# A change to a kernel

A Trainium2 kernel in raw Bass. Each change is traced through the code before it is run; then its result is given, and at the end why.

## The inputs

From the reference program:

~~~python
kernel_name = 'mk_macaron_d1_jaxref_r8_1f7a91'
~~~

The reference program's inputs, by name, type and shape:

~~~text
L0_attn_x: float32 [1, 2048, 128]
L0_attn_in_proj_w: float32 [128, 288]
L0_attn_conv_w: float32 [4, 1, 288]
L0_attn_conv_b: float32 [288]
L0_attn_theta: float32 [1, 1, 32, 4, 4]
L0_attn_decay_slopes: float32 [28]
L0_attn_anchor_slopes: float32 [4]
L0_attn_score_scale: float32 [32]
L0_attn_deriv_logits: float32 [3]
L0_attn_norm_scale: float32 [32]
L0_attn_W_re: float32 [16, 4]
L0_attn_W_im: float32 [16, 4]
L0_attn_out_proj_w: float32 [128, 128]
L0_ffn_gate_w: float32 [8, 128]
L0_ffn_gate_b: float32 [8]
L0_ffn_w1: float32 [8, 512, 128]
L0_ffn_b1: float32 [8, 512]
L0_ffn_w2: float32 [8, 128, 512]
L0_ffn_b2: float32 [8, 128]
~~~

## The kernel

This version passes the check below. Parts that the changes do not touch are left out, as marked.

~~~python
from contextlib import ExitStack
import numpy as np
import concourse.bass as bass
from concourse import mybir
F32 = mybir.dt.float32
BF16 = mybir.dt.bfloat16
I32 = mybir.dt.int32
ALU = mybir.AluOpType
ACT = mybir.ActivationFunctionType
AX = mybir.AxisListType
P = 128
L = 2048
D = 128
NT = L // P
GT = 4
NG = NT // GT
CH = GT * P
E = 8
HID = 512
# ... lines 20 to 25 stand in the diff
ACT_M = (M, M, M, M)
A = 4
CK = 4
PAD = CK - 1
# ... lines 30 to 32 left out
ROUND = 12582912.0
ROUND_POS = 8388608.0
TWO_PI = float(np.nextafter(np.float32(2 * np.pi), np.float32(0)))
# ... lines 36 to 39 left out
        self.engine, self.semaphore, self.count = engine, semaphore, 0
    def did(self, instruction):
        self.count += 1
        instruction.then_inc(self.semaphore, 1)
    def wait(self):
        self.engine.wait_ge(self.semaphore, self.count)
    def then(self, instruction):
        self.did(instruction)
        self.wait()
def build(nc, x, gate_w, gate_b, w1, b1, w2, b2, in_w, conv_w, conv_b, theta, score_par, deriv,
          norm_scale, w_reim, out_w, out):
    with ExitStack() as ctx:
        def sb(name, shape, dt=F32):
            return ctx.enter_context(nc.sbuf_tensor(name, shape, dt))
        def pb(name, shape=(P, 512), dt=F32):
            return ctx.enter_context(nc.psum_tensor(name, list(shape), dt))
        def sem(name):
            return ctx.enter_context(nc.semaphore(name))
# ... lines 58 to 73 stand in the diff
        ns_sb = sb("ns_sb", [P, 2, M])
        wri_sb = sb("wri_sb", [P, 2, M, H])
# ... lines 76 to 81 left out
        ones_b = sb("ones_b", [P, P], BF16)
        rev_e = sb("rev_e", [P, E])
        ones_n = sb("ones_n", [P, P])
        pass_no = sb("pass_no", [P, NPASS])
# ... lines 86 to 88 left out
        half_pi = sb("half_pi", [P, 1])
# ... lines 90 to 96 left out
        rows = sb("rows", [P, NT, 2, D])
# ... lines 98 to 107 left out
        tok_i = sb("tok_i", [P, NT], I32)
# ... lines 109 to 118 stand in the diff
        pw = sx
        val = sb("val", [P, 2, CH])
        gate = sb("gate", [P, NG, CH])
        in_blk = val[:, :, :].rearrange("p i n -> p (i n)").bitcast(BF16)[:, 0:NT * 3 * NT].rearrange(
            "p (n i b) -> p n i b", i=3, b=NT)
        ub = sb("ub", [P, M, CH])
        vb = sb("vb", [P, M, CH])
# ... lines 126 to 143 stand in the diff
        p_t = pb("p_t")
        p_m = pb("p_m")
        p_a = pb("p_a")
        p_b = pb("p_b")
        p_c = pb("p_c")
# ... lines 149 to 155 stand in the diff
        p_hd = (p_y, p_x)
        unread = p_t
        p_turned = lambda q: (p_t, p_d, p_c, p_b)[q % NG] if q < 2 * NG or q == 3 * NG - 1 else p_t
        LOG = p_a[:, 0:P].rearrange("p (n e) -> p n e", e=E)
# ... lines 160 to 162 left out
        SUMS = p_m[:, 3 * P:4 * P]
# ... lines 164 to 167 left out
        s_w1 = sem("s_w1")
        s_w2 = sem("s_w2")
        s_b = sem("s_b")
# ... lines 171 to 180 left out
        th_ready = sem("th_ready")
# ... lines 182 to 185 left out
        rstd_ready = sem("rstd_ready")
# ... lines 187 to 191 left out
        lg_done = sem("lg_done")
# ... lines 193 to 198 stand in the diff
        tok_ready = sem("tok_ready")
# ... lines 200 to 202 left out
        h_done = sem("h_done")
        w1_ready = sem("w1_ready")
        hT_ready = sem("hT_ready")
        y_done = sem("y_done")
        xb_ready = sem("xb_ready")
# ... lines 208 to 215 left out
        zv_done = sem("zv_done")
        zg_done = sem("zg_done")
        pwp_done = sem("pwp_done")
        val_ready = sem("val_ready")
        gate_ready = sem("gate_ready")
        ua_ready = sem("ua_ready")
        v_ready = sem("v_ready")
# ... lines 223 to 225 left out
        r_ready = sem("r_ready")
        abs_ready = sem("abs_ready")
        sin_ready = sem("sin_ready")
        cos_ready = sem("cos_ready")
        g_ready = sem("g_ready")
        im_ready = sem("im_ready")
        re_ready = sem("re_ready")
        re_sums = sem("re_sums")
        im_sums = sem("im_sums")
        sums_ready = sem("sums_ready")
# ... lines 236 to 238 left out
        sq_ready = sem("sq_ready")
# ... lines 240 to 245 stand in the diff
        rsp_done = sem("rsp_done")
        yg_ready = sem("yg_ready")
        yt_ready = sem("yt_ready")
        o_done = sem("o_done")
# ... lines 250 to 255 stand in the diff
                by_v = sum(V_TILES) * f + sum(V_TILES[:g])
                engine.wait_ge(xn_ready, by_v + min(n + 1, V_TILES[g]))
                if n >= V_TILES[g]:
                    engine.wait_ge(xna_ready, GT * q - by_v + n + 1 - V_TILES[g])
            elif g == NG - 1:
                engine.wait_ge(xn_ready, 2 * sum(V_TILES) + n + 1)
# ... lines 262 to 265 left out
        def _(sp):
# ... lines 267 to 273 left out
            for dst, src in ((inw_sb[:, :], in_w),
# ... lines 275 to 277 left out
                             (th_sb[:, :], theta), (sp_sb[:, :], score_par),
                             (dl_sb[:, :], deriv.broadcast_to([P, 3])),
# ... lines 280 to 288 stand in the diff
                    if f == 0:
                        sp.wait_ge(s_x[g], 16)
                        xn_waits(sp, g, GT - 1)
                    else:
                        sp.wait_ge(x_ready, g + 1)
                        xn_waits(sp, 2 * NG + g, GT - 1)
# ... lines 295 to 304 left out
        def _(pool):
# ... lines 306 to 321 left out
            steps.did(g_.memset(xT[:, 0:PAD], 0.0))
# ... lines 323 to 329 stand in the diff
            steps.did(g_.iota(tile_no[:, :], pattern=[[1, NT]], base=0, channel_multiplier=0, allow_small_or_imprecise_dtypes=True))
            g_.iota(head_i[:, :], pattern=[[0, 1]], base=0, channel_multiplier=1).then_inc(const_ready, 1)
# ... lines 332 to 349 left out
            for c in range(NG):
                e = expand[K * c:K * (c + 1), :]
                steps.then(g_.affine_select(out=e, in_=e, compare_op=ALU.is_ge, fill=0.0, base=0, pattern=[[1, P]], channel_multiplier=-H))
# ... lines 353 to 358 stand in the diff
                pool.wait_ge(slot_ready, f + 1)
                col = lambda ap: ap.rearrange("p (n a) -> p n a", a=1).broadcast_to([P, NT, NT])
                g_.tensor_tensor(in_blk[:, :, 0, :], in_blk[:, :, 2, :], col(tile_no[:, :]), ALU.mult).then_inc(in_blk_ready, 1)
            def passes(f):
                dst = (x1_rows, out)[f]
# ... lines 364 to 378 left out
            def polynomial(c):
                x_c = val[:, c % 2, :]
                pool.wait_ge(val_ready, c + 1)
                if c == 0:
                    pool.wait_ge(dmix_ready, 1)
                if c >= 2:
                    pool.wait_ge(g_ready, c - 1)
# ... lines 386 to 406 stand in the diff
        @block.scalar
        def _(act):
            def normalise(f):
                act.wait_ge(rstd_ready, f + 1)
# ... lines 411 to 413 left out
                for g in range(NG):
                    for n in range(GT * g + V_TILES[g], GT * (g + 1)):
                        nc.scalar.activation(xn[:, n, :], xr[:, n, :], ACT.Identity, scale=ln[:, 6, n:n + 1],
                                             bias=ln[:, 3, n:n + 1]).then_inc(xna_ready, 1)
            def expand_rs(c):
                act.wait_ge(root_ready, c + 1)
                if c >= 1:
                    act.wait_ge(rsp_done, c)
# ... lines 422 to 434 stand in the diff
                                         bias=ln[:, 3, n:n + 1]).then_inc(xna_ready, 1)
            def to_free(q):
                g = q % NG
                act.wait_ge(xt_done, q + 1)
                nc.scalar.copy(xT[:, PAD + CH * g:PAD + CH * (g + 1)], p_turned(q)[:, :]).then_inc(xT_ready, 1)
# ... lines 440 to 443 left out
            def roots(f):
                act.wait_ge(var_ready, f + 1)
                nc.scalar.activation(ln[:, 6, :], ln[:, 7, :], ACT.Sqrt).then_inc(sd_ready, 1)
            def time_weights():
                act.wait_ge(pre_dve, 1)
                nc.scalar.activation(ln1[:, 1:2], ln1[:, 0:1], ACT.Exp, scale=-1.0).then_inc(pre_act, 1)
                act.wait_ge(pre_dve, 2)
                nc.scalar.activation(dl_sb[:, :], dl_sb[:, :], ACT.Exp).then_inc(pre_act, 1)
                act.wait_ge(pre_dve, 3)
                nc.scalar.activation(tw[:, :], pos[:, :], ACT.Exp, scale=ln1[:, 0:1]).then_inc(pre_act, 1)
            act.wait_ge(ones_ready, 1)
            nc.scalar.activation(spare[:, :], ones_b[:, 0:1], ACT.Sqrt)
            roots(0)
            normalise(0)
            to_free(0)
            to_free(1)
            act.wait_ge(lgT_done, 1)
            nc.scalar.copy(sx[:, :], p_x[:, :]).then_inc(lgT_ready, 1)
            tokens_in_block(0)
            def passes(f):
                p0, x0 = NPASS * f, NT * f
# ... lines 465 to 488 stand in the diff
                    act.wait_ge(poly_ready, c - 1)
                    act.wait_ge(ua_ready, sum(ACT_M[:c - 1]))
                nc.scalar.activation(val[:, c % 2, :], p_a[:, :], ACT.Identity, bias=cbv_sb[:, 0:1]).then_inc(val_ready, 1)
            def score_copy():
                act.wait_ge(s_done, 1)
                nc.scalar.copy(zs[:, 0:PAD], p_y[:, 0:PAD]).then_inc(zs_ready, 1)
                nc.scalar.copy(zs[:, PAD:PAD + CH], p_x[:, :]).then_inc(zs_ready, 1)
            def score_exp():
                act.wait_ge(sx_ready, 1)
                nc.scalar.activation(sx[:, :], sx[:, :], ACT.Exp).then_inc(ex_ready, 1)
            def gates(c):
                act.wait_ge(zg_done, c + 1)
# ... lines 501 to 526 stand in the diff
            def real_squares(c):
                if c >= 1:
                    act.wait_ge(parts_done, c)
                act.wait_ge(re_sums, M * (c + 1))
                nc.scalar.activation(sq[:, 0:M, :], num[:, 0:M, :], ACT.Square).then_inc(sq_ready, 1)
            def imag_squares(c):
                act.wait_ge(im_sums, M * (c + 1))
                nc.scalar.activation(sq[:, M:2 * M, :], num[:, M:2 * M, :], ACT.Square).then_inc(sq_ready, 1)
            def folded_squares(c):
                act.wait_ge(parts_done, c + 1)
                if c >= 1:
                    act.wait_ge(sq_done, c)
                nc.scalar.copy(parts[:, :], p_m[:, :]).then_inc(parts_ready, 1)
            passes(0)
            time_weights()
            nc.scalar.activation(spare[:, :], ones_b[:, 0:1], ACT.Sqrt)
            roots(1)
            normalise(1)
# ... lines 545 to 587 stand in the diff
            passes(1)
        @block.tensor
        def _(pe):
            mm = nc.tensor.matmul
            def keep_warm(n):
                ones = ones_b[:, :].rearrange("p (a n) -> p a n", a=1).broadcast_to([P, GT, P])
                for _ in range(n):
                    mm(p_b[:, :], ones_b[:, :], ones, start=True, stop=True)
            def turn(q):
                if 2 * NG < q < 3 * NG - 1:
                    pe.wait_ge(xT_ready, q - NG)
                for n in range(GT):
                    xn_waits(pe, q, n)
                    last = nc.tensor.transpose(p_turned(q)[:, P * n:P * (n + 1)], xn[:, GT * (q % NG) + n, :], ident[:, :])
                last.then_inc(xt_done, 1)
# ... lines 603 to 636 left out
            def slot_tokens(f):
                pe.wait_ge(in_blk_ready, 2 * (f + 1))
                for n in range(NT):
                    if n % (NT // 2) == 0:
                        pe.wait_ge(in_slot_ready, 2 * f + n // (NT // 2) + 1)
                    last = mm(p_c[:, 0:2 * NT], in_slot[:, :, n], in_blk[:, n, 0:2, :].rearrange("p i b -> p (i b)"),
                              start=(n == 0), stop=(n == NT - 1))
                last.then_inc(inv_done, 1)
            def passes(f):
                p0, x0 = NPASS * f, NT * f
# ... lines 647 to 661 stand in the diff
                    pe.wait_ge(hT_ready, p0 + i + 1)
                    if p0 + i >= 2:
                        pe.wait_ge(yb_ready, p0 + i - 1)
                    for j in range(HC):
                        last = mm(p_ys[i % 2][:, 0:P], hT[:, i % 2, P * j:P * (j + 1)],
                                  w2_sb[:, bass.ds(e, 1), j, :].rearrange("p a d -> p (a d)"),
# ... lines 668 to 692 stand in the diff
                    last = mm(p_a[:, :], cw_sb[:, j, 0:D], xT[:, CH * c + j:CH * c + j + CH], start=(j == 0), stop=(j == CK - 1))
                last.then_inc(zv_done, 1)
            def project_gates(c):
                if c >= 1:
                    pe.wait_ge(gate_ready, c)
                for j in range(CK):
                    last = mm(p_b[:, :], cw_sb[:, j, D:2 * D], xT[:, CH * c + j:CH * c + j + CH], start=(j == 0), stop=(j == CK - 1))
                last.then_inc(zg_done, 1)
            def spread(dst, src):
                return nc.tensor.transpose(dst, src.rearrange("p k h -> p (k h)"), ident[:, :])
            def weights(c):
                pe.wait_ge(pw_ready, 1)
                if c >= 1:
                    pe.wait_ge(g_ready, c)
                rows_c = slice(K * c, K * (c + 1))
                mm(p_c[:, :], expand[rows_c, :], pw[rows_c, :], start=True, stop=True).then_inc(pwp_done, 1)
# ... lines 709 to 726 left out
            def square_sums(c):
                pe.wait_ge(parts_ready, c + 1)
                for n in range(GT):
                    last = mm(SUMS[:, K * n:K * (n + 1)], parts[:, P * n:P * (n + 1)], fold[:, :], start=True, stop=True)
                last.then_inc(sq_done, 1)
# ... lines 732 to 739 left out
            def head(c, i):
                if i < M:
                    pe.wait_ge(re_sums, M * c + i + 1)
                else:
                    pe.wait_ge(im_sums, M * c + i - M + 1)
                return mm(p_hd[c % 2][:, :], wbd_sb[:, i, :, :].rearrange("p k h -> p (k h)"), num[:, i, :],
                          start=(i == 0), stop=(i == 2 * M - 1))
            def real_heads(c):
                if c >= 2:
                    pe.wait_ge(yt_ready, c - 1)
# ... lines 750 to 760 stand in the diff
                pe.wait_ge(yt_ready, c + 1)
                if c >= 1:
                    pe.wait_ge(x_ready, c)
                for n in range(GT):
                    last = mm(p_d[:, P * n:P * (n + 1)], ygt_of(c)[:, P * n:P * (n + 1)], ow_sb[:, :], start=True, stop=True)
# ... lines 766 to 770 left out
            for q in range(NG):
# ... lines 772 to 834 stand in the diff
        @block.vector
        def _(dve):
            steps, roots = Steps(dve, dve_step), Steps(dve, root_ready)
            v = nc.vector
            ts, tt, stt = v.tensor_scalar, v.tensor_tensor, v.scalar_tensor_tensor
            def over(ap, n):
                return ap.rearrange("p (a m) -> p a m", a=1).broadcast_to([ap.shape[0], n, ap.shape[1]])
# ... lines 842 to 880 left out
            def route(f):
# ... lines 882 to 912 left out
                steps.then(tt(past[:, :, :], each(pass_no[:, :], CUTS), over(cut8[:, 2, :], NPASS), ALU.is_ge))
                steps.then(v.tensor_reduce(pass_f[:, 0, :], past[:, :, :], AX.X, ALU.add))
# ... lines 915 to 922 stand in the diff
                steps.then(tt(past[:, :, :], each(pass_f[:, 2, :], CUTS), over(cuts, NPASS), ALU.is_ge))
                steps.then(v.tensor_reduce(pass_f[:, 3, :], past[:, :, :], AX.X, ALU.add))
                steps.then(tt(maskh[:, :], pass_f[:, 3, :], pass_f[:, 0, :], ALU.is_equal))
                steps.then(ts(maskh[:, :], maskh[:, :], 0.5, None, ALU.mult))
# ... lines 927 to 951 stand in the diff
                    dve.wait_ge(xb_ready, p0 + min(i + 2, NPASS))
                    if i == NPASS - 1:
                        dve.wait_ge(yb_ready, p0 + i)
# ... lines 955 to 970 stand in the diff
                dve.wait_ge(const_ready, 1)
                ts(ln1[:, 0:1].bitcast(I32), slope.bitcast(I32), 0x7FFFFFFF, None, ALU.bitwise_and).then_inc(pre_dve, 1)
                steps.then(v.tensor_reduce(dmix[:, 0:1], dl_sb[:, :], AX.X, ALU.max))
                ts(dl_sb[:, :], dl_sb[:, :], dmix[:, 0:1], None, ALU.subtract).then_inc(pre_dve, 1)
# ... lines 975 to 1003 left out
            def score_weights():
# ... lines 1005 to 1010 left out
                ts(sx[:, :], sx[:, :], 20.0, None, ALU.min).then_inc(sx_ready, 1)
            def time_weights():
                dve.wait_ge(ex_ready, 1)
# ... lines 1014 to 1021 stand in the diff
                if c >= 1:
# ... lines 1023 to 1051 stand in the diff
                tt(xr[:, t, :], xr[:, t, :], p_d[:, :].rearrange("p (n d) -> p n d", d=D), ALU.add).then_inc(x_ready, 1)
            def group_stats(c):
                dve.wait_ge(x_ready, c + 1)
                row_stats(GT * c, GT)
            def invert_sums(c):
# ... lines 1057 to 1063 stand in the diff
                v.reciprocal(ln[:, 7, at], ln[:, 5, at]).then_inc(var_ready, 1)
            def shifts(i, n0, nt):
                at = slice(n0, n0 + nt)
                dve.wait_ge(sd_ready, 2 + i + 1)
# ... lines 1068 to 1074 stand in the diff
            def gate_heads(c):
                dve.wait_ge(w_done, c + 1)
                dve.wait_ge(gate_ready, c + 1)
# ... lines 1078 to 1084 left out
            def to_free(q):
                g = q % NG
                dve.wait_ge(xt_done, q + 1)
                v.tensor_copy(xT[:, PAD + CH * g:PAD + CH * (g + 1)], p_turned(q)[:, :]).then_inc(xTv_ready, 1)
# ... lines 1089 to 1097 left out
            norm(1)
# ... lines 1099 to 1131 stand in the diff
            norm_last()
# ... lines 1133 to 1169 left out
~~~

## The check

Each version is built for the chip and then run in the instruction-level simulator with its race detector on. The run must end, and the outputs must be finite and agree with the reference within bounds. A version can fail by a data race, a semaphore race, a deadlock, NaN or inf, wrong values, a read of memory that it has not written, or a refusal by the build. The simulator fills memory that was never written with NaN and refuses most reads of bytes that still belong to an earlier tile.

## Change 1, to the kernel above

~~~diff
--- before.py
+++ after.py
@@ -20,6 +20,8 @@
 HC = HID // P
 CUTS = E - 1
 NPASS = NT + CUTS
+FEW = 8
+WID = HID + HC + D
 K = 32
 H = D // K
 M = 4
@@ -58,16 +60,16 @@
         pairs = nc.dram_tensor("pairs", (L, 2 * D), F32, kind="Internal").ap()
         x1_rows = nc.dram_tensor("x1_rows", (L, D), F32, kind="Internal").ap()
         pairs_v = pairs.rearrange("(n p) (i d) -> p n i d", p=P, i=2)
-        w1_sb = sb("w1_sb", [P, E, HID])
+        w1_sb = sb("w1_sb", [P, E, WID])
         w2_sb = sb("w2_sb", [P, E, HC, D])
         b1_sb = sb("b1_sb", [P, E, HC])
-        b2_sb = sb("b2_sb", [P, E, D])
         gw_sb = sb("gw_sb", [P, K])
         gb_sb = sb("gb_sb", [P, E])
         inw_sb = sb("inw_sb", [P, TOTAL])
         cw_sb = sb("cw_sb", [P, CK, 2 * D])
         cbv_sb = sb("cbv_sb", [P, 2])
         th_sb = sb("th_sb", [P, M])
+        thb_sb = sb("thb_sb", [P, M])
         sp_sb = sb("sp_sb", [P, CK + 3])
         dl_sb = sb("dl_sb", [P, 3])
         dmix = sb("dmix", [P, 8])
@@ -109,10 +111,10 @@
         past = sb("past", [P, NPASS, CUTS])
         pass_f = sb("pass_f", [P, 4, NPASS])
         maskh = sb("maskh", [P, NPASS])
-        exp_i = sb("exp_i", [P, NPASS], I32)
-        blk_i = sb("blk_i", [P, NPASS], I32)
+        exp_i = sb("exp_i", [P, NPASS + 1], I32)
+        blk_i = sb("blk_i", [P, NPASS + 1], I32)
         xT = sb("xT", [P, PAD + L])
-        w1_now = sb("w1_now", [P, 2, HID])
+        w1_now = sb("w1_now", [P, 3, WID])
         hT = sb("hT", [P, 2, HID])
         zs = sb("zs", [P, PAD + CH])
         sx = sb("sx", [P, CH])
@@ -126,18 +128,17 @@
         sn = rows[:, NT // 2:NT, :, :].rearrange("p n i d -> p (n i d)").rearrange("p (m t) -> p m t", m=M)
         cs = sb("cs", [P, M, CH])
         ga = sb("ga", [P, 2, CH])
-        g_sb = w1_now[:, 1, :]
+        g_sb = w1_now[:, 2, 0:CH]
         den = sb("den", [P, CH])
         pos = den
         earlier = sb("earlier", [P, P])
         imb = sb("imb", [P, M, CH])
         xsT = imb[:, :, :].rearrange("p m (g t) -> p (m g) t", t=P)
         num = sb("num", [P, 2 * M, CH])
-        carry = sb("carry", [P, 2 * M, 1])
+        spare = sb("spare", [P, 1])
         sq = sb("sq", [P, 2 * M, CH])
         sums_inv = sb("sums_inv", [P, P])
         parts = sb("parts", [P, CH])
-        spare = sb("spare", [P, 1])
         rs = rows[:, 0:2, :, :].rearrange("p r i (k h) -> p (r i) k h", h=H)
         ln1 = sb("ln1", [P, 5])
         slope = sp_sb[:, CK + 2:CK + 3]
@@ -149,7 +150,7 @@
         p_d = pb("p_d")
         p_y = pb("p_y")
         p_x = pb("p_x")
-        in_slot = w1_now[:, :, :].rearrange("p i n -> p (i n)").bitcast(BF16).rearrange("p (s n) -> p s n", n=NT)
+        in_slot = w1_now[:, :, :].rearrange("p i n -> p (i n)")[:, 0:P * NT // 2].bitcast(BF16).rearrange("p (s n) -> p s n", n=NT)
         INV = p_c[:, 0:2 * NT].rearrange("p (i b) -> p i b", b=NT)
         p_h = (p_a, p_b)
         p_xs, p_ys = (p_x, p_t), (p_y, p_m)
@@ -193,6 +194,7 @@
         oh_ready = sem("oh_ready")
         rank_done = sem("rank_done")
         slot_ready = sem("slot_ready")
+        b1_ready = sem("b1_ready")
         in_blk_ready = sem("in_blk_ready")
         in_slot_ready = sem("in_slot_ready")
         inv_done = sem("inv_done")
@@ -240,6 +242,7 @@
         var_ready = sem("var_ready")
         sd_ready = sem("sd_ready")
         w_done = sem("w_done")
+        w_real = sem("w_real")
         sq_done = sem("sq_done")
         root_ready = sem("root_ready")
         rs_ready = sem("rs_ready")
@@ -250,6 +253,11 @@
         dve_step = sem("dve_step")
         pool_step = sem("pool_step")
         N_SMALL = 10 * 16
+        def numbers(engine, table, i, top):
+            _, values = nc.values_load_multi_w_load_instructions(
+                table[0:1, i:min(i + FEW, NPASS)], engines=(engine,), min_val=0, max_val=top,
+                skip_runtime_bounds_check_because="the pass tables are counts of comparisons, between 0 and their limit by construction")
+            return list(values)
         def xn_waits(engine, q, n):
             f, g = divmod(q, NG)
             if f < 2:
@@ -280,9 +288,9 @@
                              (ns_sb[:, :, :], norm_scale), (wri_sb[:, :, :, :], w_reim),
                              (ow_sb[:, :], out_w)):
                 sp.dma_start(dst, src).then_inc(s_small, 16)
-            sp.dma_start(w1_sb[:, :, :], w1).then_inc(s_w1, 16)
+            sp.dma_start(w1_sb[:, :, 0:HID], w1).then_inc(s_w1, 16)
             sp.dma_start(b1_sb[:, :, :], b1).then_inc(s_b, 16)
-            sp.dma_start(b2_sb[:, :, :].rearrange("p e d -> p (e d)"), b2.broadcast_to([P, E * D])).then_inc(s_b, 16)
+            sp.dma_start(w1_sb[:, :, HID + HC:WID], b2.rearrange("a (e d) -> a e d", e=E).broadcast_to([P, E, D])).then_inc(s_b, 16)
             def store_pairs(f):
                 for g in range(NG):
                     t = slice(GT * g, GT * (g + 1))
@@ -323,7 +331,6 @@
             steps.did(g_.memset(ones_n[:, :], 1.0))
             steps.did(g_.memset(half_pi[:, :], float(np.pi / 2)))
             steps.did(g_.memset(round_c[:, :], ROUND))
-            steps.did(g_.memset(carry[:, :, :], 0.0))
             steps.did(g_.iota(rev_e[:, :], pattern=[[-1, E]], base=E, channel_multiplier=0, allow_small_or_imprecise_dtypes=True))
             steps.did(g_.iota(pass_no[:, :], pattern=[[1, NPASS]], base=0, channel_multiplier=0, allow_small_or_imprecise_dtypes=True))
             steps.did(g_.iota(tok_no[:, :], pattern=[[0, 1]], base=0, channel_multiplier=1, allow_small_or_imprecise_dtypes=True))
@@ -353,6 +360,8 @@
                 steps.then(g_.affine_select(out=e, in_=e, compare_op=ALU.is_ge, fill=0.0, base=H - 1, pattern=[[-1, P]], channel_multiplier=H))
             pool.wait_ge(s_small, N_SMALL)
             g_.tensor_scalar(th_sb[:, :], th_sb[:, :], float(1 / (2 * np.pi)), 0.0, ALU.mult, ALU.add).then_inc(th_ready, 1)
+            pool.wait_ge(th_ready, 1)
+            g_.tensor_scalar(thb_sb[:, :], th_sb[:, :], cbv_sb[:, 0:1], 0.0, ALU.mult, ALU.add).then_inc(th_ready, 1)
             g_.tensor_tensor(wri_sb[:, :, :, :], wri_sb[:, :, :, :],
                              ns_sb[:, :, :].rearrange("p r (m a) -> p r m a", a=1).broadcast_to([P, 2, M, H]), ALU.mult).then_inc(wri_ready, 1)
             def token_blocks(f):
@@ -386,21 +395,41 @@
                 ga_c = ga[:, c % 2, :]
                 steps.then(g_.tensor_scalar(ga_c, x_c, dmix[:, 6:7], dmix[:, 4:5], ALU.mult, ALU.add))
                 g_.tensor_tensor(ga_c, ga_c, x_c, ALU.mult).then_inc(poly_ready, 1)
+            def phases(c):
+                pool.wait_ge(val_ready, c + 1)
+                pool.wait_ge(r_ready, M + c - 1)
+                for m in range(M):
+                    g_.tensor_scalar(ub[:, m, :], val[:, c % 2, :], th_sb[:, m:m + 1], 0.0, ALU.mult, ALU.add).then_inc(ua_ready, 1)
+            def times_envelope(dst, src):
+                return g_.tensor_tensor(dst[:, :, :], src[:, :, :],
+                                        g_sb.rearrange("p (a m) -> p a m", a=1).broadcast_to([P, M, CH]), ALU.mult)
+            def real(c):
+                pool.wait_ge(cos_ready, c + 2)
+                pool.wait_ge(g_ready, c + 1)
+                times_envelope(cs, cs).then_inc(re_ready, 1)
             def imag(c):
                 pool.wait_ge(sin_ready, c + 1)
-                pool.wait_ge(re_ready, c + 1)
-                if c >= 1:
+                if c == 0:
+                    pool.wait_ge(re_ready, 2)
+                else:
                     pool.wait_ge(im_sums, M * c)
-                g_.tensor_tensor(imb[:, :, :], sn[:, :, :], g_sb.rearrange("p (a m) -> p a m", a=1).broadcast_to([P, M, CH]),
-                                 ALU.mult).then_inc(im_ready, 1)
+                times_envelope(imb, sn).then_inc(im_ready, 1)
             token_blocks(0)
+            pool.wait_ge(s_b, 32)
+            g_.tensor_copy(w1_sb[:, :, HID:HID + HC], b1_sb[:, :, :]).then_inc(b1_ready, 1)
             passes(0)
             polynomial(0)
+            imag(0)
             polynomial(1)
-            for c in range(NG):
+            for c in range(1, NG):
+                if c + 1 < NG:
+                    phases(c + 1)
+                if 2 <= c < NG - 1:
+                    polynomial(c + 1)
+                real(c)
+                if c == 1:
+                    polynomial(2)
                 imag(c)
-                if c + 2 < NG:
-                    polynomial(c + 2)
             token_blocks(1)
             passes(1)
             pool.wait_ge(s_scat, 16 * 2 * NT)
@@ -422,13 +451,15 @@
                 nc.scalar.activation(rs[:, :, :, :].rearrange("p n k h -> p (n k) h"),
                                      sums_inv[:, :].rearrange("p (m a) -> p m a", a=1).broadcast_to([P, P, H]),
                                      ACT.Sqrt, scale=1.0 / S_DIV).then_inc(rs_ready, 1)
+            def root_table():
+                nc.scalar.activation(spare[:, :], half_pi[:, :], ACT.Sqrt)
             def trig_table():
                 nc.scalar.activation(spare[:, :], half_pi[:, :], ACT.Sin)
             def group_roots(i, at):
                 act.wait_ge(var_ready, 2 + i + 1)
                 nc.scalar.activation(ln[:, 6, at], ln[:, 7, at], ACT.Sqrt).then_inc(sd_ready, 1)
             def normalise_group(g):
-                act.wait_ge(rstd_ready, 3 + g // 2)
+                act.wait_ge(rstd_ready, 3 + g)
                 act.wait_ge(xt_done, 2 * NG)
                 for n in range(GT * g, GT * (g + 1)):
                     nc.scalar.activation(xn[:, n, :], xr[:, n, :], ACT.Identity, scale=ln[:, 6, n:n + 1],
@@ -465,24 +496,24 @@
                 def copy_x(b):
                     act.wait_ge(tx_done, x0 + b + 1)
                     nc.scalar.copy(xsT[:, b, :], p_xs[b % 2][:, 0:P]).then_inc(xsT_ready, 1)
-                def expert(i):
-                    return act.value_load(exp_i[0:1, i:i + 1], min_val=0, max_val=E - 1)
                 def copy_w1(i, e):
-                    if p0 + i >= 2:
-                        act.wait_ge(h_done, p0 + i - 1)
-                    nc.scalar.copy(w1_now[:, i % 2, :], w1_sb[:, bass.ds(e, 1), :].rearrange("p a h -> p (a h)")).then_inc(w1_ready, 1)
+                    if p0 + i >= 3:
+                        act.wait_ge(xb_ready, p0 + i - 2)
+                    nc.scalar.copy(w1_now[:, i % 3, :], w1_sb[:, bass.ds(e, 1), :].rearrange("p a h -> p (a h)")).then_inc(w1_ready, 1)
                 act.wait_ge(ids_ready, f + 1)
+                es = [e for i in range(0, NPASS, FEW) for e in numbers(mybir.EngineType.Activation, exp_i, i, E - 1)]
                 if f == 0:
                     act.wait_ge(s_w1, 16)
+                    act.wait_ge(s_b, 32)
+                    act.wait_ge(b1_ready, 1)
                 act.wait_ge(tok_ready, f + 1)
                 for i in range(NPASS):
-                    e = expert(i)
                     if i < 2:
-                        copy_w1(i, e)
+                        copy_w1(i, es[i])
                     if i < NT:
                         copy_x(i)
                     if i >= 2:
-                        copy_w1(i, e)
+                        copy_w1(i, es[i])
             def values(c):
                 act.wait_ge(zv_done, c + 1)
                 if c >= 2:
@@ -501,26 +532,38 @@
                 nc.scalar.activation(gate[:, c, :], p_b[:, :], ACT.Silu, bias=cbv_sb[:, 1:2]).then_inc(gate_ready, 1)
             def phases(c):
                 act.wait_ge(val_ready, c + 1)
-                if c >= 1:
-                    act.wait_ge(r_ready, c)
+                act.wait_ge(r_ready, M + c - 1)
                 act.wait_ge(th_ready, 1)
                 for m in range(M - ACT_M[c], M):
                     nc.scalar.activation(ub[:, m, :], val[:, c % 2, :], ACT.Identity, scale=th_sb[:, m:m + 1]).then_inc(ua_ready, 1)
+            def first_phases(m0):
+                act.wait_ge(zv_done, 1)
+                act.wait_ge(th_ready, 2)
+                for m in range(m0, m0 + 2):
+                    nc.scalar.activation(ub[:, m, :], p_a[:, :], ACT.Identity, scale=th_sb[:, m:m + 1],
+                                         bias=thb_sb[:, m:m + 1]).then_inc(ua_ready, 1)
+            def first_cosine(m0):
+                half = cs[:, m0:m0 + 2, :]
+                act.wait_ge(r_ready, m0 + 2)
+                nc.scalar.activation(half, vb[:, m0:m0 + 2, :], ACT.Abs).then_inc(abs_ready, 1)
+                act.wait_ge(abs_ready, m0 // 2 + 1)
+                nc.scalar.activation(half, half, ACT.Sin, scale=-TWO_PI, bias=half_pi[:, :]).then_inc(cos_ready, 1)
+            def first_sine():
+                act.wait_ge(r_ready, M)
+                nc.scalar.activation(sn[:, :, :], vb[:, :, :], ACT.Sin, scale=-TWO_PI).then_inc(sin_ready, 1)
             def round_phase(c):
                 act.wait_ge(ua_ready, sum(ACT_M[:c + 1]))
-                if c >= 1:
-                    act.wait_ge(sin_ready, c)
+                act.wait_ge(sin_ready, c)
                 nc.scalar.activation(vb[:, :, :], ub[:, :, :], ACT.Identity, bias=round_c[:, :]).then_inc(v_ready, 1)
-            def trig(c):
-                act.wait_ge(r_ready, c + 1)
-                if c >= 1:
-                    act.wait_ge(re_sums, M * c)
+            def cosine(c):
+                act.wait_ge(r_ready, M + c)
+                act.wait_ge(re_sums, M * c)
                 nc.scalar.activation(cs[:, :, :], vb[:, :, :], ACT.Abs).then_inc(abs_ready, 1)
-                if c >= 1:
-                    act.wait_ge(im_ready, c)
+                act.wait_ge(abs_ready, c + 2)
+                nc.scalar.activation(cs[:, :, :], cs[:, :, :], ACT.Sin, scale=-TWO_PI, bias=half_pi[:, :]).then_inc(cos_ready, 1)
+            def sine(c):
+                act.wait_ge(im_ready, c)
                 nc.scalar.activation(sn[:, :, :], vb[:, :, :], ACT.Sin, scale=-TWO_PI).then_inc(sin_ready, 1)
-                act.wait_ge(abs_ready, c + 1)
-                nc.scalar.activation(cs[:, :, :], cs[:, :, :], ACT.Sin, scale=-TWO_PI, bias=half_pi[:, :]).then_inc(cos_ready, 1)
             def den_squares():
                 act.wait_ge(den_ready, 1)
                 nc.scalar.activation(den[:, :], den[:, :], ACT.Square, scale=float(np.sqrt(EPS / S_DIV))).then_inc(den2_ready, 1)
@@ -545,43 +588,53 @@
             to_free(NG)
             to_free(NG + 1)
             nc.scalar.activation(spare[:, :], ones_b[:, 0:1], ACT.Exp)
+            score_copy()
             values(0)
-            score_copy()
-            phases(0)
-            round_phase(0)
+            first_phases(0)
             score_exp()
+            first_phases(2)
+            gates(0)
+            first_cosine(0)
+            first_cosine(2)
+            first_sine()
             values(1)
-            gates(0)
-            trig(0)
             phases(1)
             round_phase(1)
-            den_squares()
+            real_squares(0)
             values(2)
             gates(1)
-            for c in range(NG):
-                if c >= 1:
-                    expand_rs(c - 1)
-                if 1 <= c < NG - 1:
+            cosine(1)
+            sine(1)
+            den_squares()
+            imag_squares(0)
+            values(NG - 1)
+            round_phase(2)
+            for c in range(1, NG):
+                folded_squares(c - 1)
+                if c + 1 < NG:
+                    gates(c + 1)
+                root_table()
+                if c == NG - 1:
+                    group_roots(0, slice(0, GT))
+                expand_rs(c - 1)
+                if c + 1 < NG:
                     trig_table()
+                    cosine(c + 1)
+                else:
+                    normalise_group(0)
                 real_squares(c)
+                imag_squares(c)
                 if c + 1 < NG:
-                    trig(c + 1)
-                imag_squares(c)
-                if c + 3 < NG:
-                    values(c + 3)
-                if c + 2 < NG:
-                    phases(c + 2)
-                folded_squares(c)
+                    sine(c + 1)
                 if c + 2 < NG:
                     round_phase(c + 2)
-                    gates(c + 2)
-            group_roots(0, slice(0, 2 * GT))
+            to_free(2 * NG)
+            folded_squares(NG - 1)
             expand_rs(NG - 1)
-            normalise_group(0)
+            group_roots(1, slice(GT, 2 * GT))
             normalise_group(1)
-            to_free(2 * NG)
             to_free(2 * NG + 1)
-            group_roots(1, slice(2 * GT, NT))
+            group_roots(2, slice(2 * GT, NT))
             normalise_group(NG - 2)
             to_free(3 * NG - 2)
             tokens_in_block(1)
@@ -647,15 +700,11 @@
                 def turn_x(b):
                     pe.wait_ge(s_rows[b], 16 * (f + 1))
                     nc.tensor.transpose(p_xs[b % 2][:, 0:P], rows[:, b, 0, :], ident[:, :]).then_inc(tx_done, 1)
-                def expert(i):
-                    return pe.value_load(exp_i[0:1, i:i + 1], min_val=0, max_val=E - 1)
-                def sorted_block(i):
-                    return pe.value_load(blk_i[0:1, i:i + 1], min_val=0, max_val=NT - 1)
                 def hidden(i, b):
                     pe.wait_ge(xsT_ready, x0 + min(i, NT - 1) + 1)
                     pe.wait_ge(w1_ready, p0 + i + 1)
                     for j in range(HC):
-                        last = mm(p_h[i % 2][:, P * j:P * (j + 1)], w1_now[:, i % 2, P * j:P * (j + 1)],
+                        last = mm(p_h[i % 2][:, P * j:P * (j + 1)], w1_now[:, i % 3, P * j:P * (j + 1)],
                                   xsT[:, bass.ds(b, 1), :].rearrange("p a n -> p (a n)"), start=True, stop=True)
                     last.then_inc(h_done, 1)
                 def expert_out(i, e):
@@ -668,25 +717,33 @@
                                   start=(j == 0), stop=(j == HC - 1))
                     last.then_inc(y_done, 1)
                 pe.wait_ge(ids_ready, f + 1)
+                bs = numbers(mybir.EngineType.PE, blk_i, 0, NT - 1)
+                es = numbers(mybir.EngineType.PE, exp_i, 0, E - 1)
                 turn_x(0)
                 turn_x(1)
-                hidden(0, sorted_block(0))
+                hidden(0, bs[0])
+                bs += numbers(mybir.EngineType.PE, blk_i, FEW, NT - 1)
                 pe.wait_ge(s_w2, 16)
                 for i in range(NPASS):
-                    e = expert(i)
-                    if i + 1 < NPASS:
-                        b = sorted_block(i + 1)
                     if i + 2 < NT:
                         turn_x(i + 2)
                     if i + 1 < NPASS:
-                        hidden(i + 1, b)
-                    expert_out(i, e)
+                        hidden(i + 1, bs[i + 1])
+                    expert_out(i, es[i])
+                    if i == 0:
+                        es += numbers(mybir.EngineType.PE, exp_i, FEW, E - 1)
+                    if i == 1:
+                        bs += numbers(mybir.EngineType.PE, blk_i, 2 * FEW, NT - 1)
+                    if i == 2:
+                        es += numbers(mybir.EngineType.PE, exp_i, 2 * FEW, E - 1)
             def scores():
                 for c in range(NG):
                     mm(p_x[K * c:K * (c + 1), :], inw_sb[:, 2 * D:TOTAL], xT[:, PAD + CH * c:PAD + CH * (c + 1)], start=True, stop=True)
                     last = mm(p_y[K * c:K * (c + 1), 0:PAD], inw_sb[:, 2 * D:TOTAL], xT[:, CH * c:CH * c + PAD], start=True, stop=True)
                 last.then_inc(s_done, 1)
             def project_values(c):
+                if c == 1:
+                    pe.wait_ge(ua_ready, M)
                 if c >= 1:
                     pe.wait_ge(val_ready, c)
                 for j in range(CK):
@@ -750,11 +807,12 @@
                 else:
                     pe.wait_ge(zs_ready, 2)
                 for i in range(M):
-                    head(c, i)
+                    if c >= 1 and i == M // 2:
+                        square_sums(c - 1)
+                    last = head(c, i)
+                last.then_inc(w_real, 1)
             def imag_heads(c):
                 for i in range(M, 2 * M):
-                    if c == NG - 1 and i == 2 * M - 1:
-                        square_parts(c, (1,))
                     last = head(c, i)
                 last.then_inc(w_done, 1)
             def outputs(c):
@@ -772,63 +830,63 @@
                 turn(q)
             all_logits()
             ranks(0)
-            keep_warm(18)
+            keep_warm(10)
             slot_tokens(0)
             keep_warm(16)
             passes(0)
             pe.wait_ge(s_x1[0], 16)
-            keep_warm(24)
+            keep_warm(20)
             turn(NG)
             turn(NG + 1)
             turn(NG + 2)
             turn(NG + 3)
             pe.wait_ge(wz_ready, 1)
             pe.wait_ge(wbd_ready, 2 * M)
-            xT_wait(NG)
-            project_values(0)
             xT_wait(NG + 1)
             xT_wait(2 * NG - 1)
             scores()
-            project_values(1)
+            project_values(0)
             project_gates(0)
             weights(0)
+            project_values(1)
+            weights(1)
+            project_gates(1)
             project_values(2)
             group_sums()
-            weights(1)
-            project_gates(1)
-            project_values(3)
             for c in range(NG):
                 real_heads(c)
                 if c >= 1:
                     spread_rs(c - 1)
+                if c == 0:
+                    project_values(NG - 1)
+                elif c + 1 < NG:
+                    project_gates(c + 1)
                 if c + 2 < NG:
-                    project_gates(c + 2)
+                    weights(c + 2)
                 if c == NG - 1:
                     square_parts(c, (0,))
                 imag_heads(c)
+                if c == NG - 1:
+                    square_parts(c, (1,))
+                if c >= 1:
+                    outputs(c - 1)
                 if c < NG - 1:
                     square_parts(c)
-                    if c >= 1:
-                        outputs(c - 1)
-                    if c + 2 < NG:
-                        weights(c + 2)
-                square_sums(c)
-            outputs(NG - 2)
+            turn(2 * NG)
+            square_sums(NG - 1)
             spread_rs(NG - 1)
-            pe.wait_ge(gate_ready, NG)
-            keep_warm(4)
-            turn(2 * NG)
             outputs(NG - 1)
             turn(2 * NG + 1)
+            pe.wait_ge(gate_ready, NG)
             logits(2 * NG)
             logits(2 * NG + 1)
-            keep_warm(18)
+            keep_warm(6)
             turn(3 * NG - 2)
             turn(3 * NG - 1)
             logits(3 * NG - 2)
             logits(3 * NG - 1)
             ranks(1)
-            keep_warm(17)
+            keep_warm(10)
             slot_tokens(1)
             keep_warm(20)
             passes(1)
@@ -915,8 +973,8 @@
                 dve.wait_ge(inv_done, f + 1)
                 steps.then(ts(inv[:, :], INV[:, 0, :], float(P), None, ALU.mult))
                 tt(tok_i[:, :], inv[:, :], INV[:, 1, :], ALU.add).then_inc(tok_ready, 1)
-                steps.did(v.tensor_copy(exp_i[:, :], pass_f[:, 0, :]))
-                steps.then(tt(blk_i[:, :], pass_no[:, :], pass_f[:, 0, :], ALU.subtract))
+                steps.did(v.tensor_copy(exp_i[:, 0:NPASS], pass_f[:, 0, :]))
+                steps.then(tt(blk_i[:, 0:NPASS], pass_no[:, :], pass_f[:, 0, :], ALU.subtract))
                 tt(pass_f[:, 1, :], pass_no[:, :], pass_f[:, 0, :], ALU.subtract).then_inc(ids_ready, 1)
                 dve.wait_ge(ids_ready, f + 1)
                 steps.then(ts(pass_f[:, 2, :], pass_f[:, 1, :], float(P), tok_no[:, 0:1], ALU.mult, ALU.add))
@@ -927,25 +985,22 @@
                 dve.wait_ge(tok_ready, f + 1)
             def passes(f):
                 p0 = NPASS * f
-                def expert(i):
-                    return dve.value_load(exp_i[0:1, i:i + 1], min_val=0, max_val=E - 1)
-                def sorted_row(i):
-                    b = dve.value_load(blk_i[0:1, i:i + 1], min_val=0, max_val=NT - 1)
-                    return rows[:, bass.ds(b, 1), 1, :].rearrange("p a d -> p (a d)")
-                def relu(i, e):
+                def relu(i):
                     dve.wait_ge(h_done, p0 + i + 1)
+                    if i == 0:
+                        dve.wait_ge(w1_ready, p0 + 1)
                     if p0 + i >= 2:
                         dve.wait_ge(y_done, p0 + i - 1)
                     for j in range(HC):
                         last = ts(hT[:, i % 2, P * j:P * (j + 1)], p_h[i % 2][:, P * j:P * (j + 1)],
-                                  b1_sb[:, bass.ds(e, 1), j], 0.0, ALU.add, ALU.max)
+                                  w1_now[:, i % 3, HID + j:HID + j + 1], 0.0, ALU.add, ALU.max)
                     last.then_inc(hT_ready, 1)
-                def add_bias(i, e, x):
+                def add_bias(i, x):
                     if i == 1:
                         dve.wait_ge(xb_ready, p0 + 1)
                     if i >= 2:
                         dve.wait_ge(yb_ready, p0 + i - 1)
-                    stt(x, b2_sb[:, bass.ds(e, 1), :].rearrange("p a d -> p (a d)"), maskh[:, i:i + 1], x,
+                    stt(x, w1_now[:, i % 3, HID + HC:WID], maskh[:, i:i + 1], x,
                         ALU.mult, ALU.add).then_inc(xb_ready, 1)
                 def add_out(i, x):
                     dve.wait_ge(y_done, p0 + i + 1)
@@ -955,16 +1010,15 @@
                     stt(x, p_ys[i % 2][:, 0:P], maskh[:, i:i + 1], x, ALU.mult, ALU.add).then_inc(yb_ready, 1)
                 if f == 0:
                     dve.wait_ge(s_b, 32)
-                e, x = expert(0), sorted_row(0)
-                relu(0, e)
-                add_bias(0, e, x)
+                bs = [b for i in range(0, NPASS, FEW) for b in numbers(mybir.EngineType.DVE, blk_i, i, NT - 1)]
+                xs = [rows[:, bass.ds(b, 1), 1, :].rearrange("p a d -> p (a d)") for b in bs]
+                relu(0)
+                add_bias(0, xs[0])
                 for i in range(NPASS):
                     if i + 1 < NPASS:
-                        e, x_next = expert(i + 1), sorted_row(i + 1)
-                        relu(i + 1, e)
-                        add_bias(i + 1, e, x_next)
-                    add_out(i, x)
-                    x = x_next
+                        relu(i + 1)
+                        add_bias(i + 1, xs[i + 1])
+                    add_out(i, xs[i])
             def time_axis():
                 dve.wait_ge(s_small, N_SMALL)
                 dve.wait_ge(pos_ready, NG)
@@ -1014,8 +1068,20 @@
                 dve.wait_ge(pre_act, 3)
                 tt(pw[:, :], sx[:, :], tw[:, :], ALU.mult).then_inc(pw_ready, 1)
             def reduce_phase(c):
-                dve.wait_ge(v_ready, c + 1)
+                dve.wait_ge(v_ready, c)
                 stt(vb[:, :, :], vb[:, :, :], ROUND, ub[:, :, :], ALU.subtract, ALU.subtract).then_inc(r_ready, 1)
+            def first_reduce(m):
+                dve.wait_ge(ua_ready, m + 1)
+                steps.then(ts(vb[:, m, :], ub[:, m, :], ROUND, ROUND, ALU.add, ALU.subtract))
+                tt(vb[:, m, :], vb[:, m, :], ub[:, m, :], ALU.subtract).then_inc(r_ready, 1)
+            def first_real(m0):
+                half = cs[:, m0:m0 + 2, :]
+                dve.wait_ge(cos_ready, m0 // 2 + 1)
+                dve.wait_ge(g_ready, 1)
+                tt(half, half, over(g_sb, 2), ALU.mult).then_inc(re_ready, 1)
+                dve.wait_ge(re_ready, m0 // 2 + 1)
+                for m in range(m0, m0 + 2):
+                    v.tensor_tensor_scan(num[:, m, :], cs[:, m, :], unread[:, :], 0.0, ALU.add, ALU.bypass).then_inc(re_sums, 1)
             def envelope(c):
                 dve.wait_ge(poly_ready, c + 1)
                 dve.wait_ge(pwp_done, c + 1)
@@ -1023,29 +1089,23 @@
                     dve.wait_ge(im_ready, c)
                 stt(g_sb, ga[:, c % 2, :], dmix[:, 3:4], p_c[:, :], ALU.add, ALU.mult).then_inc(g_ready, 1)
             def den_sums():
-                v.tensor_tensor_scan(den[:, :], pw[:, :], pw[:, :], 0.0, ALU.add, ALU.bypass).then_inc(sums_ready, 1)
+                v.tensor_tensor_scan(den[:, :], pw[:, :], unread[:, :], 0.0, ALU.add, ALU.bypass).then_inc(sums_ready, 1)
+            def den_floor():
                 dve.wait_ge(before_done, 1)
                 ts(den[:, :], den[:, :], BEFORE, 1e-4, ALU.add, ALU.max).then_inc(den_ready, 1)
-            def real(c):
-                dve.wait_ge(cos_ready, c + 1)
-                dve.wait_ge(g_ready, c + 1)
-                tt(cs[:, :, :], cs[:, :, :], over(g_sb, M), ALU.mult).then_inc(re_ready, 1)
             def real_sums(c):
-                dve.wait_ge(re_ready, c + 1)
-                if c >= 1:
-                    dve.wait_ge(sq_ready, 2 * c - 1)
+                dve.wait_ge(re_ready, c + 2)
+                dve.wait_ge(sq_ready, 2 * c - 1)
+                dve.wait_ge(w_real, c)
+                for m in range(M):
+                    v.tensor_tensor_scan(num[:, m, :], cs[:, m, :], unread[:, :], num[:, m, CH - 1:CH] if c else 0.0, ALU.add, ALU.bypass).then_inc(re_sums, 1)
+            def imag_sums(c):
+                dve.wait_ge(im_ready, c + 1)
+                if c >= 1:
+                    dve.wait_ge(sq_ready, 2 * c)
                     dve.wait_ge(w_done, c)
                 for m in range(M):
-                    v.tensor_tensor_scan(num[:, m, :], cs[:, m, :], unread[:, :], carry[:, m, :], ALU.add, ALU.bypass).then_inc(re_sums, 1)
-            def imag_sums(c):
-                dve.wait_ge(im_ready, c + 1)
-                if c >= 1:
-                    dve.wait_ge(sq_ready, 2 * c)
-                for m in range(M):
-                    v.tensor_tensor_scan(num[:, M + m, :], imb[:, m, :], unread[:, :], carry[:, M + m, :], ALU.add, ALU.bypass).then_inc(im_sums, 1)
-                dve.wait_ge(re_sums, M * (c + 1))
-                dve.wait_ge(im_sums, M * (c + 1))
-                steps.then(v.tensor_copy(carry[:, 0:2 * M, :], num[:, 0:2 * M, CH - 1:CH]))
+                    v.tensor_tensor_scan(num[:, M + m, :], imb[:, m, :], unread[:, :], num[:, M + m, CH - 1:CH] if c else 0.0, ALU.add, ALU.bypass).then_inc(im_sums, 1)
             def attend(c):
                 dve.wait_ge(o_done, c + 1)
                 t = slice(GT * c, GT * (c + 1))
@@ -1057,7 +1117,7 @@
                 dve.wait_ge(sq_done, c + 1)
                 if c >= 1:
                     dve.wait_ge(rs_ready, c)
-                roots.did(v.reciprocal(sums_inv[:, :], SUMS))
+                v.reciprocal(sums_inv[:, :], SUMS).then_inc(root_ready, 1)
             def invert_variances(n0, nt):
                 at = slice(n0, n0 + nt)
                 moments(n0, nt, ln[:, 5, at])
@@ -1068,7 +1128,7 @@
                 stt(ln[:, 3, at], ln[:, 4, at], -1.0, ln[:, 6, at], ALU.mult, ALU.mult).then_inc(rstd_ready, 1)
             def norm_last():
                 invert_variances(2 * GT, 2 * GT)
-                shifts(1, 2 * GT, 2 * GT)
+                shifts(2, 2 * GT, 2 * GT)
                 dve.wait_ge(xt_done, 2 * NG)
                 normalise(3 * NG - 1, NT - GT, ln[:, 6, :], NT - GT)
                 to_free(3 * NG - 1)
@@ -1099,33 +1159,43 @@
             to_free(NG + 2)
             to_free(NG + 3)
             score_weights()
-            reduce_phase(0)
+            first_reduce(0)
+            first_reduce(1)
             time_weights()
+            first_reduce(2)
+            first_reduce(3)
             envelope(0)
+            first_real(0)
+            first_real(2)
             den_sums()
-            real(0)
             for c in range(NG):
-                if c >= 1:
+                if c:
+                    real_sums(c)
                     invert_sums(c - 1)
-                real_sums(c)
+                if c == NG - 1:
+                    shifts(0, 0, GT)
                 if c + 1 < NG:
                     reduce_phase(c + 1)
+                if c == 0:
+                    den_floor()
+                if c + 1 < NG:
+                    envelope(c + 1)
                 imag_sums(c)
+                if c >= 2:
+                    attend(c - 2)
                 if c >= 1:
                     gate_heads(c - 1)
                     scale_heads(c - 1)
                 if c >= 2:
-                    attend(c - 2)
                     group_stats(c - 2)
-                if c + 1 < NG:
-                    envelope(c + 1)
-                    real(c + 1)
-            invert_variances(0, 2 * GT)
+                if c == 2:
+                    invert_variances(0, GT)
             gate_heads(NG - 1)
             invert_sums(NG - 1)
-            shifts(0, 0, 2 * GT)
             attend(NG - 2)
             group_stats(NG - 2)
+            invert_variances(GT, GT)
+            shifts(1, GT, GT)
             scale_heads(NG - 1)
             attend(NG - 1)
             group_stats(NG - 1)
~~~

### Trace

1. The diff in order.
   - Constants FEW=8 and WID=512+4+128=644.
   - `w1_sb` takes in b1 and b2. `thb_sb` is new, and the tables grow to 24 columns.
   - `w1_now` gets three slots, and `g_sb` moves to slot 2. `carry` goes, `spare` moves, and `in_slot` is cut to 1024 words.
   - Semaphores `b1_ready` and `w_real` are new, and `numbers` is a grouped register load.
   - SP loads go into strided `w1_sb`.
   - Pool: the carry memset goes; `thb_sb`, `phases`, `real`, the b1 copy and a new order come in.
   - ACT: `root_table`, per-group `normalise_group`, three weight slots, `first_*` functions, `cosine`/`sine`, a new loop.
   - PE: grouped loads, an added `ua_ready` wait, `square_sums` inside `real_heads`, a new loop.
   - DVE: bias from `w1_now`, `first_reduce`, `first_real`, scan seeds from `num`, split variances, a new loop.

2. Does three-slot `w1_now` hold? `copy_w1(i)` waits `xb_ready >= p0 + i - 2`. For i=3, f=0 that is 1, which is `add_bias(0)`, the last reader of slot 0. It follows `relu(0)`, which waited on `h_done` 1, so hidden(0) is done too. For i=22 the wait is 20, which is add_bias(19), slot 1, and 22%3=1. `relu(i)` for i≥1 waits `h_done`, and hidden waited `w1_ready`. `in_slot` covers words 0..1023 and `g_sb` starts at word 1288, so they are disjoint.

3. Who writes the bias columns? SP writes columns 516..643 with `s_b` to 32. Pool copies b1 into 512..515 after `s_b` 32. ACT waits `s_w1`, `s_b` 32 and `b1_ready` 1. Every column is written before the copy. The table slices are 0:8, 8:16 and 16:23, so the added column 23 lies outside each slice.

4. First group's phases. PE writes p_a in `project_values(0)`. ACT reads it in `values(0)` and `first_phases`, and `project_values(1)` waits `ua_ready` 4 and `val_ready` 1. The bias is th·cb, written by Pool under `th_ready` 2. `first_reduce` gives `r_ready` 1..4, and `phases(1)` waits 4+1-1=4. `round_phase(1)` waits `sin_ready` 1 and gives `v_ready` 1. `reduce_phase(1)` waits 1 and gives `r_ready` 5. Pool `phases(2)` waits 5. The counts agree.

5. Cosines and envelope. `first_cosine` gives `abs_ready` 1 and 2 and `cos_ready` 1 and 2. `first_real` gives `re_ready` 1 and 2 and `re_sums` 4. `cosine(1)` waits `re_sums` 4 and `abs_ready` 3. Pool `real(1)` waits `cos_ready` 3 and `g_ready` 2 and gives `re_ready` 3, which `real_sums(1)` waits for. `envelope(1)` waits `im_ready` 1, so it overwrites `g_sb` only after imag(0).

6. Do the scans' reads of p_t meet `turn(2 * NG)`, now earlier? PE issues that turn after `imag_heads(3)`, whose last head waits `im_sums` 16, the last scan. The reads are over by then.

7. Group statistics. `invert_variances` gives `var_ready` 3, 4, 5 and `group_roots` i=0,1,2 waits 3, 4, 5. `shifts` gives `rstd_ready` 3, 4, 5, matching `3 + g` for g=0,1,2.

8. Start of the main loop, c=0. PE runs real_heads(0), `project_values(3)` (`val_ready` 3), `weights(2)` (`g_ready` 2), imag_heads(0), square_parts(0). DVE runs reduce_phase(1), den_floor, envelope(1), imag_sums(0). ACT runs through values(3) and round_phase(2), whose `ua_ready` 12 comes from Pool phases(2). All of this can move.

9. Trip c=1, gates and roots together. ACT issues, in order, `folded_squares(c - 1)`, `gates(c + 1)`, `root_table()`, `expand_rs(c - 1)`: folded_squares(0), gates(2), root table, expand_rs(0). `gates(2)` opens with `act.wait_ge(zg_done, c + 1)`, a wait for 3.

10. Who brings `zg_done` to 3? `project_gates(0)` and `project_gates(1)` before the loop give 2. In the loop c=0 takes the `project_values(NG - 1)` branch, so the third call is `project_gates(c + 1)` at c=1. On PE that trip reads `real_heads(1)`, then `spread_rs(0)`, then `project_gates(2)`.

11. Can `spread_rs(0)` pass before ACT reaches `expand_rs(0)`? It transposes `rs` through `spread`. `rs` for group 0 is written only by the Sqrt activation of `expand_rs(0)`, with `.then_inc(rs_ready, 1)`. The body of `spread_rs` is left out. A transpose of `rs` must be ordered behind that write, or it can read `rs` before it is written, and `expand_rs(c)` in turn waits `rsp_done`. The printed handshake of `rs_ready` and `rsp_done` implies a wait for `rs_ready` 1 there.

12. Is there another source for either count? `rs_ready` is incremented in `expand_rs` alone, and the first call is in trip c=1, behind gates(2) on the same ACT stream. `zg_done` is incremented in `project_gates` alone. So ACT waits at gates(2) for PE's project_gates(2), which sits behind spread_rs(0), which waits for expand_rs(0), behind gates(2). The waits close a cycle.

13. Could the old order have had it too? Previously `gates(c + 2)` closed a trip: gates(2) came at the end of ACT's c=0, and PE's `project_gates(2)` also in c=0, before any spread. The new placement on PE's queue creates the cycle.

14. Do the others stop? PE's real_heads(1) goes through: `square_sums(0)` waits `parts_ready` 1, which folded_squares(0) gives before gates(2). DVE inverts the sums and passes envelope(2) and imag_sums(1), then in `scale_heads(0)` needs the spread roots (`rsp_done`, body left out). Pool halts later for cosines that ACT never issues. Nothing outside ACT and PE can release the pair.

15. Weighing. Memory placement and the counts of steps 2 to 7 close. The cycle of steps 9 to 12 does not depend on timing, since each engine's waits are taken in program order. The one hidden link is the `rs_ready` wait in `spread_rs`; were it absent, the cycle would not close and `spread_rs(0)` would read `rs` before its write. The forecast is a hang in trip c=1 of the first middle-section loop, before any output is written.

Verdict before the run: it deadlocks (chance of passing: 4 in 100).

### Result

The version deadlocked.

~~~text
DeadlockException: Deadlock detected!
simulate(): machine quiescent with 11 timeline(s) still parked — deadlock:
  Core 0: PE waits for ACT, ACT waits for PE.
  Core 0: PE is stuck at I-2608 (EventSemaphore, just before kernel.py:759): rs_ready (Sem203) is 0 and must be >= 1. ACT I-877 (Activation, kernel.py:451) would add 1, but comes 3 instructions after I-874, where ACT is stuck; 3 more instructions would add to it.
  Core 0: ACT is stuck at I-874 (Activation, kernel.py:532): zg_done (Sem174) is 2 and must be >= 3. PE I-2617 (Matmult, kernel.py:756) would add 1, but comes 8 instructions after I-2608, where PE is stuck; 1 more instruction would add to it.
  Core 0: DVE is stuck at I-4776 (EventSemaphore, just before kernel.py:1144): rsp_done (Sem204) is 0 and must be >= 1. PE I-2612 (Matmult, kernel.py:759) would add 1, but comes 4 instructions after I-2608, where PE is stuck; 3 more instructions would add to it.
  Core 0: PL is stuck at I-366 (EventSemaphore, just before kernel.py:404): cos_ready (Sem186)
~~~

## Trying a fix

Steps 9 to 12 found this. PE, at `rs_ready` 0, needs ACT's add at line 451; ACT, at `zg_done` 2, needs PE's at 756, 8 instructions behind PE's stop. The repair puts `project_gates(c + 1)` before `spread_rs(c - 1)`, keeping ACT's new order. The message is cut at PL.

~~~diff
--- before.py
+++ after.py
@@ -856,10 +856,10 @@
             for c in range(NG):
                 real_heads(c)
-                if c >= 1:
-                    spread_rs(c - 1)
                 if c == 0:
                     project_values(NG - 1)
                 elif c + 1 < NG:
                     project_gates(c + 1)
+                if c >= 1:
+                    spread_rs(c - 1)
                 if c + 2 < NG:
                     weights(c + 2)
~~~

At c=1 `project_gates(2)` needs only `gate_ready` 2, given before the loop, so `zg_done` reaches 3 and ACT goes on to `expand_rs(0)`; c=2 repeats this with 3 and 4. The new risk is p_b: the left-out `spread_rs` likely writes another bank, since `project_gates` never waited for its reader. Later counts seem to close in the last trip and tail, but races that the hang hid may show. Chance of passing: 77 in 100.

The patched version failed with a data race.

~~~text
RaceCondition: Single-core race (core 0)
WRITE(spare) without proper synchronization with prior op WRITE(spare) which is Activation instruction #98, but this WRITE is only synchronized with Activation instructions through #96.
Prior Instruction I-875 : ACT Activation out=[dt.float32@spare_set:[[1, 128], [1, 1]]] in=[dt.float32@half_pi_set:[[1, 128], [1, 1]], 0, 1, 0] func=ActivationFunctionType.Sqrt 
Current Instruction I-878 : ACT Activation out=[dt.float32@spare_set:[[1, 128], [1, 1]]] in=[dt.float32@half_pi_set:[[1, 128], [1, 1]], 0, 1, 0] func=ActivationFunctionType.Sin 
~~~

### A second try, on top of the first

The run passes the old stop: the first fault is gone, and a second, which the hang hid, now shows. In trip c=1 `root_table()` writes `spare` at I-875 (Activation #98) and `trig_table()` writes it again at I-878, while ACT is known complete only through #96. Between them stand the Sqrt of `expand_rs(0)`, whose waits `root_ready` 1 and `rsp_done` count other engines' older work; nothing waits for #98. The added `root_table()` set this off. Trip c=2 has the same pair; trip 3 has no `trig_table()`. From `trig_table()` to the next `root_table()` the `abs_ready` wait in `cosine` orders the writes. One repair is an ACT wait on a completion after #98. `rs_ready` c, from `expand_rs(c - 1)`, gives one without a new semaphore or more SBUF.

~~~diff
--- before.py
+++ after.py
@@ -619,4 +619,5 @@
                 expand_rs(c - 1)
                 if c + 1 < NG:
+                    act.wait_ge(rs_ready, c)
                     trig_table()
                     cosine(c + 1)
~~~

`rs_ready` reaches c when the Sqrt issued just before the wait ends, and the strictly ordered ACT queue has then finished `root_table()`. Its next increment comes later on ACT, so the count is safe, and the wait adds no need on another engine. What remains is the untried part: trips 2 and 3, the split variances and the second block may hold a further race, likely in lines left out. Chance of passing: 72 in 100.

The patched version passed the check.

The run confirms the new PE order and the wait; neither ran on a chip. Together they cure both faults. Try 2 errs on `expand_rs(0)`: `rsp_done` stands under `if c >= 1:`, so `root_ready` 1 is its one wait. Try 1 guessed at `spread_rs`'s bank; the pass agrees with it. No printed line reads `spare`, so by the printed lines the race could not change an output; the wait still gives the two writes a real order. A second column of `spare` for `trig_table()` would take away the shared bytes instead.

## Why change 1 failed

The deciding rule is that a queue cannot pass its own unmet wait, so two queues that each wait for an instruction behind the other's wait stay stopped. The Trainium skill's "Debugging Trainium Hangs" names an unsatisfiable set of semaphore waits as a usual cause of hangs, so a chip would hang too (not run). The second rule is that two ACT writes to the same SBUF bytes need a wait or an explicit drain between them that covers the first one's completion; for the wait, the first one's own increment or that of a later compute instruction in the same in-order queue will do. Before the change no `root_table` wrote `spare` ahead of `trig_table`.

The trace in hindsight. Steps 9 to 12 decided the hang and hold. Step 11 rested on the left-out body of `spread_rs`; the message settles that it waits for `rs_ready` >= 1, so the alternative of step 15, a read of `rs` before its write, falls away. Step 14 also leaned on left-out bodies, and the message confirms where DVE and Pool stop. Step 13 names what protected the old order: `project_gates(2)` ran in trip c=0, before any spread. Step 1 lists `root_table`, but no step weighs its write to `spare` against that of `trig_table`; the hang hid that race. The patched version leaves the lines that steps 2 to 7 rest on unchanged, and it passed.

To carry over. When a change moves a producer behind a handshake on one engine and its consumer stands ahead of the other half of that handshake on another, write both queues side by side for the first trip that reaches both, here c=1, and check that neither wait needs an instruction behind the other. Check each new write to a shared scratch tile too, even where all its writers are on one engine.
